# A change to a kernel

A Trainium2 kernel in raw Bass. Each change is traced through the code before it is run; then its result is given, and at the end why.

## The inputs

From the reference program:

~~~python
kernel_name = 'mk_seq_postln_d1_jaxref_r4_55e439'
~~~

The reference program's inputs, by name, type and shape:

~~~text
L0_attn_x: float32 [2, 2048, 256]
L0_attn_Wq: float32 [1024, 256]
L0_attn_Wk: float32 [1024, 256]
L0_attn_Wv: float32 [256, 256]
L0_attn_Wdl: float32 [192, 256]
L0_attn_Wdt: float32 [16, 256]
L0_attn_Wout: float32 [256, 256]
L0_attn_A_log: float32 [16]
L0_attn_dt_bias: float32 [16]
L0_attn_Lp: float32 [16, 12]
L0_attn_ln_g: float32 [256]
L0_attn_ln_b: float32 [256]
L0_ffn_wf: float32 [256, 256]
L0_ffn_uf: float32 [256, 256]
L0_ffn_bf: float32 [256]
L0_ffn_wi: float32 [256, 256]
L0_ffn_ui: float32 [256, 256]
L0_ffn_bi: float32 [256]
L0_ffn_wc: float32 [256, 256]
L0_ffn_uc: float32 [256, 256]
L0_ffn_bc: float32 [256]
L0_ffn_wo: float32 [256, 256]
L0_ffn_uo: float32 [256, 256]
L0_ffn_bo: float32 [256]
L0_ffn_in_c: float32 [256]
~~~

## The kernel

This version passes the check below. Parts that the changes do not touch are left out, as marked.

~~~python
import numpy as np
import concourse.bass as bass
from concourse import mybir
from contextlib import ExitStack
P = 128
F32 = mybir.dt.float32
F32R = mybir.dt.float32r
ALU = mybir.AluOpType
ACT = mybir.ActivationFunctionType
AX = mybir.AxisListType
H = 16
LV = 12
NL = LV + 1
NT = 4096
NC = NT // P
CB = 16
NSG = NC // 2
NG = 4 * NC
# ... lines 19 to 32 left out
STEPS = range(-3, NG + 13)
FIRST_FFN = NG - 1
SPLIT_AT = [NG - 16 + i for i in (0, 1, 2, 3, 4, 5, 6, 8)]
SPLIT = [0, 4, 1, 5, 2, 6, 3, 7]
def token_jobs(s):
    out = []
    for d, j in ((12, 7), (0, 0), (0, 1), (1, 2), (3, 8), (5, 3), (7, 4), (8, 5)):
        if j == 7 and s > NG - 12:
            d = 10
        n = s + 11 - d
        if n % 8 == 0 and (0 if j == 7 else 1) <= n // 8 < NSG:
            out.append((n // 8, j))
    return out
# ... lines 46 to 51 stand in the diff
    return (s - d) // 4 if s >= d and (s - d) % 4 == 0 and (s - d) // 4 < NC else None
def split_x_at(s):
    return (s + 13) // 8 if s % 8 == 3 and 2 <= (s + 13) // 8 < NSG else None
def misc_jobs(s):
# ... lines 56 to 63 stand in the diff
            out += [("state", ci, 0)]
    for sg, j in token_jobs(s):
        if j == 3:
            out += [("cgt", sg, 0)]
        if j == 5:
            out += [("cft", sg, 0)]
    for sg, j in token_jobs(s):
# ... lines 71 to 73 left out
MISC = {}
for _s in range(-4, NG):
    for _job in misc_jobs(_s) if _s > -4 else [("tok", 0, 0), ("tok", 0, 1), ("cgt", 0, 0), ("cft", 0, 0)]:
        MISC[_job] = (len(MISC) % 2, len(MISC) // 2)
INTER = {ci: n for n, ci in enumerate([c for c in range(NC) if c % CB])}
STATE = {ci: n for n, ci in enumerate([c for c in range(NC) if c % CB < CB - 1])}
MERGE = {ci: n for n, ci in enumerate([c for c in STATE if c % 4 == 3])}
def runs(cc):
    out = []
    for l in [l for l in range(4) if cc >> l & 1]:
        if out and out[-1][0] + out[-1][2] == l:
            out[-1][2] += 1
        else:
            out.append([l, bin(cc & (1 << l) - 1).count("1"), 1])
# ... lines 88 to 106 left out
EARLY = {NG - 5: ("t", 0, 0), NG - 4: ("x", 0, 0, 0, 0), NG - 3: ("t", 0, 1)}
FIRST_BIAS = NG - 6
# ... lines 109 to 111 left out
def units_at(s):
    n = s - FIRST_FFN
    if s in EARLY:
        return [EARLY[s]]
    return [] if n < 0 else [u for g in (GROUPS[n:] if s == STEPS[-1] else GROUPS[n:n + 1]) for u in g]
def program(nc, x, xT, wqk, wtok, wout, wffn, cst, bcv, fv, out):
    ctx = ExitStack()
# ... lines 119 to 124 stand in the diff
            return ctx.enter_context(nc.semaphore(name))
        banks = [ctx.enter_context(nc.psum_tensor(f"bank{i}", [P, 512], F32)) for i in range(8)]
        XP, YB, MB = banks[1:5], banks[5], banks[6:8]
        xs = sb("xs", [P, NC, 256])
        wH, wL = [sb(n, [P, 2, 2048], F32R) for n in ("wH", "wL")]
        wtH, wtL = [sb(n, [P, 2, 464], F32R) for n in ("wtH", "wtL")]
        xt = [sb(f"xt{i}", [P, 2, 256]) for i in range(2)]
        wo = sb("wo", [P, 2, 256])
        cs = sb("cs", [P, C_CT])
        bv = sb("bv", [P, B_END])
# ... lines 135 to 142 stand in the diff
        rs1 = sb("rs1", [P, 1])
        st2 = sb("st2", [P, 6])
        mv2 = sb("mv2", [P, 2])
        lr2 = sb("lr2", [P, 1])
        rs2 = sb("rs2", [P, 1])
        b0 = sb("b0", [P, 2, 3])
        c0H, c0L = [sb(n, [P, 2, 2], F32R) for n in ("c0H", "c0L")]
        mv3 = sb("mv3", [P, NC, 2])
        rs3 = sb("rs3", [P, NC])
        lr3 = sb("lr3", [P, NC])
        nm3 = sb("nm3", [P, NC])
        nb3 = sb("nb3", [P, NC])
# ... lines 155 to 175 left out
        KT = [KT0, sb1("KT1", [P, 8, 256])]
        Kt = sb1("Kt", [P, 1024])
        cB = [sb1(f"cB{i}", [P, 4, 2, 128]) for i in range(2)]
        zt = sb1("zt", [P, 4, 256])
        S = sb1("S", [P, 4, 4, 48])
# ... lines 181 to 183 left out
        W = sb1("W", [P, H, 128])
        zs = [sb1(f"zs{i}", [P, 256]) for i in range(2)]
        first.close()
        yT = [sb(f"yT{t}", [P, 2, 512]) for t in range(2)]
        ys = [[[sb(f"{n}{t}{i}", [P, 2, 512], F32R) for t in range(2)] for n in ("yH", "yL")] for i in range(2)]
        yH, yL = [[[ys[i][n][t] for i in range(2)] for t in range(2)] for n in range(2)]
        gb = [[sb(f"g{i}{n}", [P, 512]) for n in range(3)] for i in range(2)]
        c1 = [sb(f"c1{i}", [P, 2, 512]) for i in range(2)]
        c1H, c1L, c2H, c2L = [[sb(f"{n}{i}", [P, 2, 512], F32R) for i in range(2)] for n in ("c1H", "c1L", "c2H", "c2L")]
        cu = [sb(f"cu{i}", [P, 256]) for i in range(2)]
        hh = [sb(f"hh{i}", [P, 512]) for i in range(2)]
        st3 = sb("st3", [P, 4, 6])
        ident = cs[:, C_ID:C_ID + 128]
        c0 = fvs[:, 6:8]
        ring = [banks[0:3], [banks[3], banks[6], banks[7]]]
        wt0 = W[:, :, :].rearrange("p h t -> p (h t)")[:, 0:928].rearrange("p (k n) -> p k n", k=2)
        w0 = [t[:, :, :].rearrange("p m t -> p (m t)") for t in (QT[1], KT[1])]
        def kt(ap):
            return ap.rearrange("(k p) n -> p k n", p=P)
        xv = x.rearrange("(n p) d -> p n d", p=P)
        ov = out.rearrange("(t n p) d -> p t n d", t=2, p=P)
        l_wt, l_cst, l_wo, l_out, l_c = sem("l_wt"), sem("l_cst"), sem("l_wo"), sem("l_out"), sem("l_c")
        l_bv, l_b2 = sem("l_bv"), sem("l_b2")
# ... lines 207 to 216 stand in the diff
        a_wh, a_xh, a_ea, a_qk = sem("a_wh"), sem("a_xh"), sem("a_ea"), sem("a_qk")
        a_u, a_l1, a_lw, a_ln = sem("a_u"), sem("a_l1"), sem("a_lw"), sem("a_ln")
        a_dv, a_dec, a_coef = sem("a_dv"), sem("a_dec"), sem("a_coef")
        a_e = sem("a_e")
        a_wf, a_c0, a_yh, a_g = sem("a_wf"), sem("a_c0"), sem("a_yh"), sem("a_g")
        a_c1, a_c2, a_hh, a_nb, a_out = sem("a_c1"), sem("a_c2"), sem("a_hh"), sem("a_nb"), sem("a_out")
        d_own, d_wl, d_pre, d_abs = sem("d_own"), sem("d_wl"), sem("d_pre"), sem("d_abs")
        d_lp = sem("d_lp")
        d_gg, d_tm, d_ll = sem("d_gg"), sem("d_tm"), sem("d_ll")
        d_red, d_ct = sem("d_red"), sem("d_ct")
        d_w, d_yt, d_S = sem("d_w"), sem("d_yt"), sem("d_S")
# ... lines 228 to 234 stand in the diff
        g_wf, g_c0, g_c1l, g_c2l, g_hh, g_rs3 = [sem(n) for n in ("g_wf", "g_c0", "g_c1l", "g_c2l", "g_hh", "g_rs3")]
        m_free = [sem("m_free0"), sem("m_free1")]
        def wcol(n, mt=None):
            return slice(256 * n + 128 * mt, 256 * n + 128 * mt + 128) if mt is not None else slice(256 * n, 256 * n + 256)
        block = ctx.enter_context(nc.Block())
        @block.sync
        def _(e):
            def load_x(sg):
                e.dma_start(xs[:, 2 * sg:2 * sg + 2, :], xv[:, 2 * sg:2 * sg + 2, :]).then_inc(l_x[sg], 16)
            def load_xt(sg):
                e.dma_start(xt[sg % 2][:, :, :], kt(xT)[:, :, 256 * sg:256 * sg + 256]).then_inc(l_xt[sg % 2], 16)
            def load_wf(i):
                if i < 2:
                    e.wait_ge(g_xl, NSG - 2 + i)
# ... lines 249 to 252 left out
            def load_coefs(sg):
                m, u = MISC["cft", sg, 0]
                e.wait_ge(m_free[m], u + 1)
                e.dma_start(scr.rearrange("a l c t -> (a l) (c t)"), cT[:, :]).then_inc(l_sc, 16)
                e.wait_ge(l_sc, 16 * sg + 16)
                for c in range(2):
                    ci = 2 * sg + c
                    if ci in INTER:
                        if ci >= 2 and ci - 2 in INTER:
                            for h in range(2):
                                m, u = MISC["inter", ci - 2, h]
                                e.wait_ge(m_free[m], u + 1)
                        for a in range(8):
                            e.dma_start(cB[c][16 * a:16 * a + 16, :, :, :].rearrange("p l u t -> p (l u) t"),
# ... lines 267 to 278 stand in the diff
                    e.wait_ge(g_yl, t + 1)
                else:
                    e.wait_ge(d_yl, TURN[blk - 1, t] - 1)
                s4 = xscr[4 * c0:4 * c0 + 16, :, :].rearrange("g f (k j t) -> j f k g t", k=2, j=4)
                for j in range(4):
                    for k in range(2):
                        e.dma_start(yT[t][32 * j:32 * j + 32, k, :].rearrange("f (g t) -> f g t", g=16),
                                    s4[j, :, k, :, :]).then_inc(l_yT[t], 16)
# ... lines 287 to 308 left out
            for s in STEPS:
                for i in [i for i in range(8) if s == (NG - 20 if i < 2 else NG - 17 + i)]:
                    load_wf(i)
                for sg, j in token_jobs(s):
                    if j == 5:
                        load_coefs(sg)
                        if sg + 2 < NSG:
                            load_x(sg + 2)
                if (sg := split_x_at(s)) is not None and sg + 2 < NSG:
                    e.wait_ge(g_xl, sg)
                    load_xt(sg + 2)
                if s in (NG - 8, NG - 7):
# ... lines 321 to 326 stand in the diff
            for n in range(16):
                if n == 2:
                    for t in range(2):
                        load_turned(3, t)
                e.wait_ge(a_out, n + 1)
                if n == 15:
                    e.wait_ge(d_out, 1)
                e.dma_start(ov[:, :, n, :], xs[:, n:n + 17:16, :]).then_inc(l_out, 16)
# ... lines 335 to 337 left out
        def wf_landed(n):
            return 16 * (NSG // 2 + n // 2 + 1)
        @block.tensor
        def _(e):
            def mm(o, a, b, start=True, stop=True):
                return e.matmul(o, a, b, start=start, stop=stop)
            def tr(o, i):
                return e.transpose(o, i, ident)
# ... lines 346 to 349 left out
            def exponents(ci):
# ... lines 351 to 355 left out
                e.wait_ge(a_qk, min(4 * ci + 9, 8 * NSG))
# ... lines 357 to 362 left out
                m.then_inc(p_x, 1)
            def scores(ci, u):
                c, b = ci % 2, (ci // 2) % 2
                e.wait_ge(a_e, 4 * ci + 2 * u + 2)
                for n in range(8):
                    r, j, q = 64 * (n % 2), n // 2, 4 * u + n // 2
                    m = mm(XP[2 * u + n % 2][:, 128 * j:128 * j + 128], KT[b][r:r + 64, q, 128 * c:128 * c + 128],
                           QT[b][r:r + 64, q, 128 * c:128 * c + 128])
                m.then_inc(p_sc, 1)
            def weigh(ci, u):
                sg, c = ci // 2, ci % 2
                e.wait_ge(d_w, 4 * ci + 2 * u + 2)
                if u == 0:
                    m, n = MISC["tok", sg, c]
                    e.wait_ge(m_free[m], n + 1)
                    if ci:
                        e.wait_ge(d_oo, ci)
                    if ci == 0:
                        e.wait_ge(g_v0, 3)
                for k in range(2):
                    for n in range(4):
                        h = 8 * k + 4 * u + n
                        v = 192 * k + 48 * n + 16 * u
                        y = e.matmul(YB[32 * n:32 * n + 32, 128 * k:128 * k + 128], V[sg % 3][:, c, v:v + 32],
# ... lines 387 to 403 stand in the diff
                    e.wait_ge(d_S, MERGE[ci - 1] + 1)
                else:
                    m, u = MISC["state", ci - 1, 0]
                    e.wait_ge(m_free[m], u + 1)
                for k in range(2):
                    m, u = MISC["inter", ci, k]
                    e.wait_ge(m_free[m], u)
                for l, i, w in runs(cc):
                    for i in range(i, i + w):
                        for o in range(2):
                            for n in range(4):
                                for k in range(2):
                                    r = slice(64 * k, 64 * k + 64)
                                    t = e.matmul(MB[MISC["inter", ci, k][0]][32 * n:32 * n + 32, 128 * i:128 * i + 128],
# ... lines 418 to 422 left out
            def turn_coefs(sg):
                m, u = MISC["cft", sg, 0]
                e.wait_ge(a_coef, sg + 1)
                e.wait_ge(m_free[m], u)
                for c in range(2):
                    t = tr(MB[m][0:64, 128 * c:128 * c + 128], cf[:, c, :])
                t.then_inc(p_cf, 1)
            def state(ci):
# ... lines 431 to 440 stand in the diff
                        k = 64 * h
                        t = e.matmul(MB[m][k:k + 64, 16 * q:16 * q + 16], Kt[:, 128 * q + k:128 * q + k + 64],
                                     Vw[b][:, c, 128 * h + 16 * q:128 * h + 16 * q + 16], start=True, stop=True,
                                     tile_position=(0, k))
                t.then_inc(p_st, 1)
            def out_proj(ci):
                e.wait_ge(d_yt, ci + 1)
# ... lines 448 to 452 left out
            def decays(sg):
                m, u = MISC["cgt", sg, 0]
                e.wait_ge(d_gg, sg + 1)
                e.wait_ge(m_free[m], u)
                g2 = ng[:, :, 0, 0:H]
                mm(MB[m][:, 0:32], cs[:, C_TRI:C_TRI + 128], g2)
                mm(MB[m][:, 32:64], cs[:, C_ONE:C_ONE + 128], g2)
                for c in range(2):
                    t = mm(MB[m][:, 64 + 128 * c:192 + 128 * c], ng[:, c, :, :].rearrange("p q h -> p (q h)"),
                           cs[:, C_TRI:C_TRI + 128])
                t.then_inc(p_cg, 1)
            def first_tokens():
                e.wait_ge(l_xt[0], 16)
                e.wait_ge(d_lp, 1)
                for c in range(2):
                    m, u = MISC["tok", 0, c]
                    for k in range(2):
                        y = mm(MB[m][:, 0:464], xt[0][:, k, 128 * c:128 * c + 128], wt0[:, k, :], k == 0, k == 1)
                    y.then_inc(p_tok, 1)
            def first_project(j):
# ... lines 473 to 478 left out
                if j >= 2:
                    e.wait_ge(a_qk, j - 1)
# ... lines 481 to 485 left out
            def tokens(sg):
# ... lines 487 to 490 left out
                for c in range(2):
                    m, u = MISC["tok", sg, c]
                    if u:
                        e.wait_ge(m_free[m], u)
                    t = slice(128 * c, 128 * c + 128)
                    for k in range(2):
                        y = mm3(MB[m][:, 0:464], xH[b][:, k, t], xL[b][:, k, t], wtH[:, k, :], wtL[:, k, :], k == 0, k == 1)
                    y.then_inc(p_tok, 1)
            def project(sg, j):
# ... lines 500 to 507 left out
                if not project_bank(j):
                    e.wait_ge(a_qk, 8 * sg + (j - 1 if j % 4 == 1 else j))
# ... lines 510 to 517 left out
            def first_bias():
                e.wait_ge(a_qk, 8 * NSG)
# ... lines 520 to 528 left out
            def gate_x(blk, t, mt, n):
# ... lines 530 to 534 left out
                elif idx == 0 and n == 1:
                    e.wait_ge(d_w, 4 * NC)
                if n == 0:
                    if blk:
                        e.wait_ge(d_yl, TURN[blk, t] - 1)
                    else:
                        e.wait_ge(g_yl, t + 1)
                if idx == 1 and n:
                    e.wait_ge(m_free[n - 1], len([m for m, u in MISC.values() if m == n - 1]))
# ... lines 544 to 570 left out
            def outputs(n):
# ... lines 572 to 579 left out
                else:
                    e.wait_ge(d_oo, NC)
# ... lines 582 to 604 left out
                first_project(j)
            turn_coefs(0)
            for s in STEPS:
                ci, n = s // 4, s % 4
                if 0 <= ci < NC and n == 0:
                    exponents(ci)
                if (c1 := chunk_at(s, 4)) is not None:
# ... lines 612 to 619 stand in the diff
                        if ci in INTER:
                            inter(ci)
                if (c1 := chunk_at(s, 6)) is not None:
                    out_proj(c1)
                for sg, j in token_jobs(s):
                    if j == 3:
                        decays(sg)
                for sg, j in project_jobs(s):
                    project(sg, j)
                if n == 3 and ci in STATE:
# ... lines 630 to 648 left out
        def _(e):
            def act(o, i, f, **kw):
                return e.activation(o, i, f, **kw)
            def split_x(sg):
# ... lines 653 to 656 left out
                act(xH[i][:, :, :], xt[sg % 2][:, :, :], ACT.Copy).then_inc(a_xh, 1)
            def split_wq(i):
                e.wait_ge(l_wq[i], 32)
                c = slice(512 * i, 512 * i + 512)
                for k in range(2):
                    act(wH[:, k, c], w0[k][:, c], ACT.Copy).then_inc(a_wh, 1)
            def project(sg, j):
                n = 5 * (j % 2) if sg == 0 else project_bank(j)
                b, q = sg % 2, j % 2 == 0
                m0 = j if q else 8 + j - 1
                src = banks[n][:, :].rearrange("p (m t) -> p m t", m=2)
                e.wait_ge(p_proj, 8 * sg + j + 1)
                if sg == 1 and j == 0:
                    e.wait_ge(d_wl, 5)
# ... lines 671 to 676 stand in the diff
                    act(KT[b][:, m0 - 8:m0 - 6, :], src, ACT.Copy).then_inc(a_qk, 1)
            def tokens(sg, j):
                b = sg % 2
                if j == 0:
                    for c in range(2):
                        m, u = MISC["tok", sg, c]
                        e.wait_ge(d_pre, 2 * sg + c + 1)
                        if sg < 3 and c == 0:
                            e.wait_ge(g_v0, sg + 1)
                        if sg >= 3 and c == 0:
                            e.wait_ge(p_y, 4 * (sg - 3) + 4)
                        for u in range(2):
                            v = act(V[sg % 3][:, c, 192 * u:192 * u + 192].rearrange("p (n o d) -> p o n d", n=4, o=3)[:, 0:3:2],
                                    MB[m][:, 128 * u:128 * u + 128].rearrange("p (o n d) -> p o n d", o=2, n=4), ACT.Copy)
                        v.then_inc(m_free[m], 1)
# ... lines 692 to 701 left out
                if j == 4:
                    e.wait_ge(d_ll, sg + 1)
                    if sg >= 2:
                        m, u = MISC["state", max(c for c in STATE if c < 2 * sg - 2), 0]
                        e.wait_ge(m_free[m], u + 1)
# ... lines 707 to 721 left out
            def turn_coefs(sg):
                m, u = MISC["cft", sg, 0]
                e.wait_ge(p_cf, sg + 1)
                if sg >= 1:
                    e.wait_ge(l_sc, 16 * sg)
                act(cT[:, :], MB[m][0:64, 0:256], ACT.Copy).then_inc(m_free[m], 1)
            def exps(ci):
                e.wait_ge(p_x, ci + 1)
                if ci:
# ... lines 731 to 743 stand in the diff
                act(wH[:, :, wcol(SPLIT[i])], xt[i % 2][:, :, :], ACT.Copy).then_inc(a_wf, 1)
            def turn_block(blk, t):
                i = blk % 2
# ... lines 747 to 753 stand in the diff
                    act(yH[t][i][:, k, :], yT[t][:, k, :], ACT.Copy).then_inc(a_yh, 1)
            def gate(blk, t, mt, n):
                y, idx = blk % 2, 4 * blk + 2 * t + mt
                e.wait_ge(p_gate, 3 * idx + n + 1)
                if n == 0:
                    if idx == 0:
                        e.wait_ge(d_b0, 1)
# ... lines 761 to 772 left out
                if t == 0:
# ... lines 774 to 776 left out
                    act(c1H[y][:, mt, :], c1[y][:, mt, :], ACT.Copy).then_inc(a_c1, 1)
                else:
# ... lines 779 to 781 left out
                    act(c2H[y][:, mt, :], gb[mt][1][:, :], ACT.Copy).then_inc(a_c2, 1)
            def gate_h(h, n):
# ... lines 784 to 789 left out
                if n == 2:
                    e.wait_ge(d_c2, 8 + h)
                    act(c2H[1][:, 1, r], gb[1][1][:, r], ACT.Copy).then_inc(a_c2, 1)
# ... lines 793 to 796 left out
            def out_norm(n):
                e.wait_ge(g_rs3, n + 1)
                act(nb3[:, n:n + 17:16], nm3[:, n:n + 17:16], ACT.Copy, scale=-1.0).then_inc(a_nb, 1)
                e.wait_ge(a_nb, n + 1)
                for c in (n, n + 16) if n < 15 else (n,):
                    a = act(xs[:, c, :], xs[:, c, :], ACT.Identity, scale=rs3[:, c:c + 1], bias=nb3[:, c:c + 1])
# ... lines 803 to 807 left out
            act(wtH[:, :, :], wt0, ACT.Copy).then_inc(a_wh, 1)
# ... lines 809 to 825 left out
            turn_coefs(0)
            for s in STEPS:
                if 0 <= s < NG and s % 4 == 0:
                    exps(s // 4)
                if s == 0:
                    tokens(1, 1)
                if (sg := split_x_at(s)) is not None:
# ... lines 833 to 840 stand in the diff
                    if j == 5:
                        turn_coefs(sg)
                if s == -1:
                    tokens(1, 0)
                for sg, j in token_jobs(s):
                    if (sg, j) not in ((1, 0), (1, 1)):
                        tokens(sg, j)
# ... lines 848 to 864 left out
        def _(e):
            made = 0
            summed = {}
            def tt(o, a, b, op):
                return e.tensor_tensor(o, a, b, op)
            def stt(o, a, s, b, op0, op1):
                return e.scalar_tensor_tensor(out=o, in0=a, scalar=s, in1=b, op0=op0, op1=op1)
            def split_wq(i, n):
                c = slice(512 * i, 512 * i + 512)
                for k in range(2):
                    e.wait_ge(a_wh, 2 + 2 * n + k)
                    tt(wL[:, k, c], w0[k][:, c], wH[:, k, c], ALU.subtract).then_inc(d_wl, 1)
            def softplus(sg):
                nonlocal made
                e.wait_ge(a_lw, sg + 1)
                for a in (1.0, -1.0):
                    e.tensor_scalar(t1[:, :, :], (t2 if a > 0 else t1)[:, :, :], a, None, ALU.add).then_inc(d_own, 1)
                    made += 1
                    e.wait_ge(d_own, made)
                tt(t1[:, :, :], t1[:, :, :], t2[:, :, :], ALU.subtract).then_inc(d_own, 1)
                made += 1
                e.wait_ge(d_own, made)
                tt(t4[:, :, :], t4[:, :, :], t1[:, :, :], ALU.mult).then_inc(d_own, 1)
                made += 1
                e.wait_ge(d_own, made)
                tt(t3[:, :, :], t3[:, :, :], t4[:, :, :], ALU.subtract).then_inc(d_own, 1)
                made += 1
                e.wait_ge(d_own, made)
# ... lines 893 to 898 stand in the diff
                    hs = slice(8 * k + 4 * u, 8 * k + 4 * u + 4)
                    tt(W[:, hs, :], XP[2 * u + k][:, :].rearrange("p (h t) -> p h t", h=4), E[:, hs, :],
                       ALU.mult).then_inc(d_w, 1)
            def inter(ci):
                nonlocal made
                cc, c = ci % CB, ci % 2
                n = bin(cc).count("1")
                e.wait_ge(p_in, INTER[ci] + 1)
                e.wait_ge(l_cB[c], 128 * len([i for i in INTER if i <= ci and i % 2 == c]))
                for k in range(2):
                    m, u = MISC["inter", ci, k]
                    for l, i, w in runs(cc):
                        src = MB[m][:, 128 * i:128 * i + 128 * w].rearrange("p (l t) -> p l t", l=w)
# ... lines 912 to 915 left out
                        z = tt(o, src, cB[c][:, l:l + w, k, :], ALU.mult)
                    z.then_inc(m_free[m], 1)
                for k in range(2):
                    m, u = MISC["inter", ci, k]
                    e.wait_ge(m_free[m], u + 1)
                if n == 4:
                    tt(zt[:, 0:2, :], zt[:, 0:2, :], zt[:, 2:4, :], ALU.add).then_inc(d_own, 1)
                if n == 3:
                    tt(zt[:, 0, :], zt[:, 0, :], zt[:, 2, :], ALU.add).then_inc(d_own, 1)
# ... lines 925 to 927 left out
                if n > 1:
                    tt(zs[ci % 2][:, :], zt[:, 0, :], zt[:, 1, :], ALU.add).then_inc(d_own, 1)
                    made += 1
                summed[ci] = made
            def turn_y(ci):
                e.wait_ge(p_y, 2 * ci + 2)
                if ci:
                    e.wait_ge(p_op, ci)
                if ci in INTER:
                    e.wait_ge(d_own, summed[ci])
                    tt(yt[:, :], YB[:, 0:256], zs[ci % 2][:, :], ALU.add).then_inc(d_yt, 1)
                else:
                    e.tensor_copy(yt[:, :], YB[:, 0:256]).then_inc(d_yt, 1)
            def state(ci):
                nonlocal made
                cc, sg, c, b = ci % CB, ci // 2, ci % 2, (ci // 2) % 2
                nb, z = cc.bit_length(), ((cc + 1) & -(cc + 1)).bit_length() - 1
                def part(l):
                    return S[:, l, :, :].rearrange("p n (o d) -> p o n d", o=3)[:, 0:3:2]
                m, u = MISC["state", ci, 0]
# ... lines 948 to 952 left out
                if nb:
                    for o in range(2):
                        s4 = S[:, 0:nb, :, 32 * o:32 * o + 16]
                        tt(s4, s4, bc(dec[b][:, c, 4 * o:4 * o + 4], 1, nb).unsqueeze(3).broadcast_to([P, nb, 4, 16]),
                           ALU.mult).then_inc(d_own, 1)
                        made += 1
                    e.wait_ge(d_own, made)
                e.wait_ge(p_st, STATE[ci] + 1)
                src = MB[m][:, 0:128].rearrange("p (o n d) -> p o n d", o=2, n=4)
                if z == 0:
                    e.tensor_copy(part(0), src).then_inc(m_free[m], 1)
                else:
                    tt(part(z), src, part(0), ALU.add).then_inc(m_free[m], 1)
                for l in range(1, z):
                    if l == 1:
                        e.wait_ge(m_free[m], u + 1)
                    last = l == z - 1
                    tt(S[:, z, :, :], S[:, z, :, :], S[:, l, :, :], ALU.add).then_inc(d_S if last else d_own, 1)
# ... lines 971 to 975 left out
                else:
                    e.wait_ge(m_free[m], u + 1)
            def out_proj(ci):
# ... lines 979 to 982 left out
                tt(oo[:, :], YB[:, 256:512], xs[:, ci, :], ALU.add).then_inc(d_oo, 1)
                e.wait_ge(d_oo, ci + 1)
                e.bn_stats(st1[:, :], oo[:, :]).then_inc(d_own, 1)
# ... lines 986 to 988 left out
            def normalise(ci):
                nonlocal made
                e.wait_ge(g_rs1, ci + 1)
                if ci:
                    e.wait_ge(g_x1, ci)
                else:
                    e.wait_ge(l_b2, 32)
                stt(oo[:, :], oo[:, :], mv1[:, 0:1], bv[:, B_G:B_G + 256], ALU.subtract, ALU.mult).then_inc(d_own, 1)
                made += 1
                e.wait_ge(d_own, made)
                stt(oo[:, :], oo[:, :], rs1[:, 0:1], bv[:, B_B:B_B + 256], ALU.mult, ALU.add).then_inc(d_nn, 1)
# ... lines 1000 to 1017 stand in the diff
                if j == 0:
                    for c in range(2):
                        m, u = MISC["tok", sg, c]
                        e.wait_ge(p_tok, 2 * sg + c + 1)
                        tt(pre[:, c, :], MB[m][:, 256:464], bv[:, B_BI:B_BI + 208], ALU.add).then_inc(d_pre, 1)
                if j == 1:
                    e.wait_ge(d_pre, 2 * sg + 2)
                    stt(t1[:, :, :], pre[:, :, :], -1.0, pre[:, :, :], ALU.mult, ALU.max).then_inc(d_abs, 1)
                if j == 2 and sg == 1:
                    softplus(1)
                if j == 8:
                    if sg > 1:
                        e.wait_ge(g_sp, sg - 1)
                    stt(t3[:, :, :], pre[:, :, :], 0.0, t3[:, :, :], ALU.max, ALU.add).then_inc(d_own, 1)
# ... lines 1032 to 1037 left out
                    tt(ng[:, :, :, 0:H], bc(sp4[:, :, :, LV], 2, 4), eA[:, :].unsqueeze(1).unsqueeze(1).broadcast_to([P, 2, 4, H]),
                       ALU.mult).then_inc(d_gg, 1)
                    e.tensor_scalar(t1[:, :, :], t3[:, :, :], TINY, None, ALU.max).then_inc(d_tm, 1)
                    e.tensor_scalar(t4[:, :, :], pre[:, :, :], LN2_64, 0.0, ALU.add, ALU.min).then_inc(d_own, 1)
                    made += 1
                if j == 3:
                    m, u = MISC["cgt", sg, 0]
# ... lines 1045 to 1048 left out
                    e.tensor_copy(cgt[:, :], MB[m][:, 0:320]).then_inc(m_free[m], 1)
                if j == 4:
                    m, u = MISC["cgt", sg, 0]
                    cg = cgt[:, 0:32].rearrange("p (c h) -> p c h", c=2)
                    tot = cgt[:, 32:64].rearrange("p (c h) -> p c h", c=2)
                    e.wait_ge(m_free[m], u + 1)
# ... lines 1055 to 1058 left out
                    tt(dcol[:, :, :], cg, tot, ALU.subtract).then_inc(d_own, 1)
                    made += 1
                    tt(t2[:, :, :], t2[:, :, :], t4[:, :, :], ALU.add).then_inc(d_own, 1)
# ... lines 1062 to 1064 left out
                    tt(ll[:, :, :].rearrange("p c (h l) -> p (c h) l", l=NL), t2v, bc(cgt[:, 0:32], 2, NL),
                       ALU.subtract).then_inc(d_ll, 1)
            def turn_levels(ci):
# ... lines 1068 to 1076 left out
                if ci >= 2:
                    e.wait_ge(p_x, ci - 1)
                e.wait_ge(d_own, made)
                e.transpose(CT[c][:, :], C[:, :, :].rearrange("p h l -> p (h l)")).then_inc(d_ct, 1)
            def first_bias():
                e.wait_ge(p_b0, 1)
                tt(b0[:, :, :].rearrange("p m n -> p (m n)"),
                   banks[0][:, 0:12].rearrange("p (n t) -> p n t", t=2)[:, :, 0], fvs[:, 0:6], ALU.add).then_inc(d_b0, 1)
            def turn_block(blk, t):
                i = blk % 2
                for k in range(2):
                    e.wait_ge(a_yh, 2 * TURN[blk, t] + k + 1)
                    y = tt(yL[t][i][:, k, :], yT[t][:, k, :], yH[t][i][:, k, :], ALU.subtract)
                y.then_inc(d_yl, 1)
            def cells(blk, t, mt):
# ... lines 1092 to 1094 left out
                tt(gb[i][1][:, :], gb[i][1][:, :], gb[i][2][:, :], ALU.mult).then_inc(d_own, 1)
                made += 1
                if t == 0:
# ... lines 1098 to 1101 left out
                    stt(c1[y][:, mt, :], gb[i][0][:, :], c0[:, mt:mt + 1], gb[i][1][:, :], ALU.mult,
                        ALU.add).then_inc(d_c1, 1)
                else:
                    tt(gb[i][0][:, :], gb[i][0][:, :], c1[y][:, mt, :], ALU.mult).then_inc(d_own, 1)
                    made += 1
                    e.wait_ge(d_own, made)
                    tt(gb[i][1][:, :], gb[i][0][:, :], gb[i][1][:, :], ALU.add).then_inc(d_c2, 1)
                    if blk == 3:
                        e.wait_ge(a_c2, 2 * blk + mt + 1)
                        tt(c2L[y][:, mt, :], gb[i][1][:, :], c2H[y][:, mt, :], ALU.subtract).then_inc(d_c2l, 1)
            def cells_h(h):
# ... lines 1113 to 1116 left out
                tt(i, i, c, ALU.mult).then_inc(d_own, 1)
                tt(f, f, c1[1][:, 1, r], ALU.mult).then_inc(d_own, 1)
                made += 2
                e.wait_ge(d_own, made)
                tt(i, f, i, ALU.add).then_inc(d_c2, 1)
                e.wait_ge(a_c2, 8 + h)
                tt(c2L[1][:, 1, r], i, c2H[1][:, 1, r], ALU.subtract).then_inc(d_c2l, 1)
            def outputs(n):
# ... lines 1125 to 1129 left out
                tt(cu[i][:, :], Ba[:, 0:256], bv[:, B_BO:B_BO + 256], ALU.add).then_inc(d_y[0], 1)
# ... lines 1131 to 1134 left out
                tt(h3, Bb[:, :].rearrange("p (t n) -> p t n", t=2), bc(cu[i][:, :], 1, 2), ALU.add).then_inc(d_y[1], 1)
            def out_stats(n):
# ... lines 1137 to 1140 left out
                else:
                    e.wait_ge(a_hh, n + 1)
                    dst = xs[:, n:n + 17:16, :]
                    tt(dst, dst, hh[i][:, :].rearrange("p (t n) -> p t n", t=2), ALU.add).then_inc(d_own, 1)
                    made += 1
                    e.wait_ge(d_own, made)
                for t in range(2):
                    e.bn_stats(st3[:, 2 * i + t, :], xs[:, n + 16 * t, :]).then_inc(d_own, 1)
# ... lines 1149 to 1152 left out
            def last_norm():
                e.wait_ge(g_rs3, 16)
                e.tensor_scalar(xs[:, 31, :], xs[:, 31, :], mv3[:, 31, 0:1], rs3[:, 31:32], ALU.subtract,
                                ALU.mult).then_inc(d_out, 1)
            e.wait_ge(l_wt, 16)
            e.wait_ge(l_bv, 16)
            tt(wt0[:, :, 256:464], wt0[:, :, 256:464], bc(bv[:, B_LP:B_LP + 208], 1, 2), ALU.mult).then_inc(d_lp, 1)
            tokens(0, 0)
            tokens(0, 1)
            e.wait_ge(a_wh, 1)
            tt(wtL[:, :, :], wt0, wtH[:, :, :], ALU.subtract).then_inc(d_wl, 1)
            softplus(0)
            tokens(0, 8)
            split_wq(0, 0)
            tokens(0, 3)
            tokens(0, 4)
# ... lines 1169 to 1174 stand in the diff
                    weights(s // 4, s % 4 - 1)
                if NG - 8 <= s < NG and s % 4 == 1:
                    weights(s // 4, 0)
                    weights(s // 4, 1)
                for sg, j in token_jobs(s - 1):
                    if j == 5 or j == 7 and sg < NSG - 1:
                        turn_levels(2 * sg + (j - 5) // 2)
                if s == NG - 7:
                    turn_levels(NC - 1)
# ... lines 1184 to 1203 left out
                if 0 <= s < NG and s % 4 == 1 and s // 4 in INTER:
                    inter(s // 4)
                if 0 <= s < NG and s % 4 == 3 and s // 4 in STATE:
                    state(s // 4)
                for sg, j in token_jobs(s):
                    tokens(sg, j)
                if (ci := chunk_at(s, 8)) is not None:
                    normalise(ci)
                if (ci := chunk_at(s, 9)) is not None:
                    outer_stats(ci)
# ... lines 1214 to 1219 stand in the diff
            def tt(o, a, b, op):
                return e.tensor_tensor(o, a, b, op)
            def split_x(sg):
                e.wait_ge(a_xh, sg)
                if sg >= 3:
                    e.wait_ge(p_proj, 8 * (sg - 2) + 8)
                i = sg % 2
                tt(xL[i][:, :, :], xt[sg % 2][:, :, :], xH[i][:, :, :], ALU.subtract).then_inc(g_xl, 1)
            def softplus(sg):
                nonlocal made
                e.wait_ge(a_lw, sg + 1)
                e.tensor_scalar(t1[:, :, :], t2[:, :, :], 1.0, None, ALU.add).then_inc(g_own, 1)
                made += 1
                e.wait_ge(g_own, made)
                e.tensor_scalar(t1[:, :, :], t1[:, :, :], -1.0, None, ALU.add).then_inc(g_own, 1)
                made += 1
                e.wait_ge(g_own, made)
                tt(t1[:, :, :], t1[:, :, :], t2[:, :, :], ALU.subtract).then_inc(g_own, 1)
                made += 1
                e.wait_ge(g_own, made)
                tt(t4[:, :, :], t4[:, :, :], t1[:, :, :], ALU.mult).then_inc(g_own, 1)
                made += 1
                e.wait_ge(g_own, made)
                tt(t3[:, :, :], t3[:, :, :], t4[:, :, :], ALU.subtract).then_inc(g_sp, 1)
            def decayed_values(sg):
# ... lines 1245 to 1247 left out
                for c in range(2):
                    m, u = MISC["tok", sg, c]
                    e.wait_ge(m_free[m], u + 1)
                if sg >= 2:
                    e.wait_ge(p_st, STATE[max(c for c in STATE if c < 2 * sg - 2)] + 1)
                for c in range(2):
                    for u in range(2):
                        w = tt(Vw[b][:, c, 128 * u:128 * u + 128].rearrange("p (o n d) -> p o n d", o=2, n=4),
                               V[sg % 3][:, c, 192 * u:192 * u + 192].rearrange("p (n o d) -> p o n d", n=4, o=3)[:, 0:3:2],
                               bc(dv[:, c, 8 * u:8 * u + 8].rearrange("p (o n) -> p o n", o=2), 3, 16), ALU.mult)
                w.then_inc(g_vw, 1)
            def levels(sg, c):
                ci = 2 * sg + c
                if ci >= 2:
                    e.wait_ge(p_x, ci - 1)
                m, u = MISC["cgt", sg, 0]
                e.wait_ge(m_free[m], u + 1)
                tt(AT[c][:, :, :], cs[:, C_AT:C_AT + 512].rearrange("p (j s) -> p j s", j=4),
                   bc(cgt[:, 64 + 128 * c:192 + 128 * c], 1, 4), ALU.add).then_inc(g_at, 1)
# ... lines 1267 to 1271 left out
                tt(prod[:, :, :, :], bc(l3[:, :, 0:4], 2, 8),
                   bc(cs[:, C_M8:C_M8 + 32].rearrange("p (s l) -> p s l", l=4), 1, H), ALU.add).then_inc(g_prod, 1)
            def root(rs, lr, var, done):
                nonlocal made
                n = list(var.shape)[1]
                tt(lr, var, cs[:, C_EPS:C_EPS + 1].broadcast_to([P, n]), ALU.add).then_inc(g_own, 1)
                made += 1
                e.wait_ge(g_own, made)
                tt(rs, lr, cs[:, C_HALF:C_HALF + 1].broadcast_to([P, n]), ALU.pow).then_inc(done, 1)
            def gates(blk, t, mt):
                y = blk % 2
                if t == 0:
# ... lines 1284 to 1286 left out
                    tt(c1L[y][:, mt, :], c1[y][:, mt, :], c1H[y][:, mt, :], ALU.subtract).then_inc(g_c1l, 1)
                elif blk < 3:
# ... lines 1289 to 1291 left out
                    tt(c2L[y][:, mt, :], gb[mt][1][:, :], c2H[y][:, mt, :], ALU.subtract).then_inc(g_c2l, 1)
            def outputs(n):
                e.wait_ge(a_hh, n + 1)
                dst = xs[:, n:n + 17:16, :]
                tt(dst, dst, hh[n % 2][:, :].rearrange("p (t n) -> p t n", t=2), ALU.add).then_inc(g_hh, 1)
# ... lines 1297 to 1300 left out
            for n, i in enumerate((1, 3)):
# ... lines 1302 to 1306 left out
                for k in range(2):
                    e.wait_ge(a_wh, 6 + 2 * n + k)
                    tt(wL[:, k, c], w0[k][:, c], wH[:, k, c], ALU.subtract).then_inc(g_wl, 1)
            decayed_values(0)
            for s in STEPS:
                if s == NG - 12:
                    e.wait_ge(a_c0, 1)
                    tt(c0L[:, :, :], bc(c0, 2, 2), c0H[:, :, :], ALU.subtract).then_inc(g_c0, 1)
                for u in units_at(s):
# ... lines 1316 to 1319 left out
                    elif u[0] == "t" and u[1] == 0:
                        for k in range(2):
                            e.wait_ge(a_yh, 2 * u[2] + k + 1)
                            y = tt(yL[u[2]][0][:, k, :], yT[u[2]][:, k, :], yH[u[2]][0][:, k, :], ALU.subtract)
                        y.then_inc(g_yl, 1)
                    elif u[0] == "o":
                        if u[1] < 16 and u[1] not in (13, 15):
                            outputs(u[1])
                        if 0 <= u[1] - 1 < 16:
# ... lines 1329 to 1334 left out
                            tt(nm3[:, r], mv3[:, r, 0], rs3[:, r], ALU.mult).then_inc(g_rs3, 1)
# ... lines 1336 to 1341 left out
                    if j == 2 and sg > 1:
                        softplus(sg)
                    if j == 5:
                        decayed_values(sg)
                    if j in (5, 7):
                        levels(sg, (j - 5) // 2)
                if (ci := chunk_at(s, 8)) is not None:
# ... lines 1349 to 1355 stand in the diff
                if s in SPLIT_AT:
                    i = SPLIT_AT.index(s)
                    c = wcol(SPLIT[i])
                    e.wait_ge(a_wf, i + 1)
                    tt(wL[:, :, c], xt[i % 2][:, :, :], wH[:, :, c], ALU.subtract).then_inc(g_wf, 1)
def constants():
    c = np.zeros((P, C_END), np.float32)
# ... lines 1363 to 1391 left out
def kernel(**a):
# ... lines 1393 to 1416 left out
    aps = [nc.dram_tensor("in_" + k, v.shape, F32, kind="ExternalInput").ap() for k, v in data.items()]
    aps.append(nc.dram_tensor("out_0", (NT, 256), F32, kind="ExternalOutput").ap())
# ... lines 1419 to 1421 left out
~~~

## The check

Each version is built for the chip and then run in the instruction-level simulator with its race detector on. The run must end, and the outputs must be finite and agree with the reference within bounds. A version can fail by a data race, a semaphore race, a deadlock, NaN or inf, wrong values, a read of memory that it has not written, or a refusal by the build. The simulator fills memory that was never written with NaN and refuses most reads of bytes that still belong to an earlier tile.

## Change 1, to the kernel above

~~~diff
--- before.py
+++ after.py
@@ -46,6 +46,12 @@
 def project_jobs(s):
     sg, j = (s + 9) // 8, (s + 9) % 8
     return [(sg, j)] if 1 <= sg < NSG else []
+def key_jobs(s):
+    out = []
+    for d, q in ((7, 0), (4, 1), (3, 2), (0, 3)):
+        if (s + d) % 8 == 0 and 1 <= (s + d) // 8 < NSG:
+            out.append(((s + d) // 8, q))
+    return out
 def project_bank(j):
     return 1 if j % 4 == 0 else 0
 def chunk_at(s, d):
@@ -56,8 +62,6 @@
     out = []
     if 0 <= s < NG:
         ci, cc = s // 4, (s // 4) % CB
-        if s % 4 == 0 and cc < CB - 1:
-            out += [("keys", ci, 0), ("keys", ci, 1)]
         if s % 4 == 1 and cc:
             out += [("inter", ci, 0), ("inter", ci, 1)]
         if s % 4 == 3 and cc < CB - 1:
@@ -119,6 +123,7 @@
     with ctx:
         scr = nc.dram_tensor("scr", (8, 8, 2, 128), F32, kind="Internal").ap()
         xscr = nc.dram_tensor("xscr", (4 * NC, 32, 256), F32, kind="Internal").ap()
+        kscr = nc.dram_tensor("kscr", (4 * NSG, 32, 2048), F32, kind="Internal").ap()
         def sb(name, shape, dt=F32):
             return ctx.enter_context(nc.sbuf_tensor(name, shape, dt))
         def sem(name):
@@ -135,8 +140,8 @@
         fvs = sb("fvs", [P, 8])
         yt = sb("yt", [P, 256])
         oo = sb("oo", [P, 256])
-        x1 = sb("x1", [P, 256])
-        tx = [sb(f"tx{i}", [P, 256]) for i in range(2)]
+        tx = sb("tx", [P, 256])
+        kx = sb("kx", [P, 512])
         st1 = sb("st1", [P, 6])
         mv1 = sb("mv1", [P, 2])
         lr1 = sb("lr1", [P, 1])
@@ -207,10 +212,11 @@
         l_wq = [sem(f"l_wq{i}") for i in range(4)]
         l_xt = [sem(f"l_xt{i}") for i in range(2)]
         l_sc, l_cB = sem("l_sc"), [sem("l_cB0"), sem("l_cB1")]
-        l_tx, l_yT = [sem("l_tx0"), sem("l_tx1")], [sem("l_yT0"), sem("l_yT1")]
+        l_tx, l_yT = sem("l_tx"), [sem("l_yT0"), sem("l_yT1")]
+        l_kx, l_k0, l_Kt = sem("l_kx"), sem("l_k0"), sem("l_Kt")
         l_x = [sem(f"l_x{i}") for i in range(NSG)]
         p_tok, p_proj, p_cg = sem("p_tok"), sem("p_proj"), sem("p_cg")
-        p_sc, p_x, p_y, p_kt = sem("p_sc"), sem("p_x"), sem("p_y"), sem("p_kt")
+        p_sc, p_x, p_y = sem("p_sc"), sem("p_x"), sem("p_y")
         p_in, p_st, p_op, p_cf = sem("p_in"), sem("p_st"), sem("p_op"), sem("p_cf")
         g_v0, g_s0 = sem("g_v0"), sem("g_s0")
         p_b0, p_gate, p_o = sem("p_b0"), sem("p_gate"), sem("p_o")
@@ -228,7 +234,7 @@
         d_oo, d_mv1, d_nn, d_mv2, d_x2 = [sem(n) for n in ("d_oo", "d_mv1", "d_nn", "d_mv2", "d_x2")]
         d_b0, d_y, d_c1, d_c2 = sem("d_b0"), [sem("d_y0"), sem("d_y1")], sem("d_c1"), sem("d_c2")
         d_c2l, d_mv3, d_out = sem("d_c2l"), sem("d_mv3"), sem("d_out")
-        d_tx, d_yl, g_yl = sem("d_tx"), sem("d_yl"), sem("g_yl")
+        d_tx, d_yl, g_yl, d_kx = sem("d_tx"), sem("d_yl"), sem("g_yl"), sem("d_kx")
         g_xl, g_sp, g_vw = sem("g_xl"), sem("g_sp"), sem("g_vw")
         g_own, g_wl, g_at, g_prod, g_ng = [sem(n) for n in ("g_own", "g_wl", "g_at", "g_prod", "g_ng")]
         g_rs1, g_x1, g_rs2 = sem("g_rs1"), sem("g_x1"), sem("g_rs2")
@@ -267,12 +273,25 @@
                                         scr[a, :, c, :].partition_broadcast(16)).then_inc(l_cB[c], 16)
             def store_turned(ci):
                 e.wait_ge(d_tx, ci + 1)
-                e.dma_start(xscr[4 * ci:4 * ci + 4, :, :].rearrange("i f c -> (i f) c"), tx[ci % 2][:, :]).then_inc(
-                    l_tx[ci % 2], 16)
+                e.dma_start(xscr[4 * ci:4 * ci + 4, :, :].rearrange("i f c -> (i f) c"), tx[:, :]).then_inc(l_tx, 16)
+            def store_keys(sg, q):
+                e.wait_ge(d_kx, 4 * sg + q + 1)
+                src, done = (kx[:, :], l_kx) if sg else (W[:, 4 * q:4 * q + 4, :].rearrange("p h t -> p (h t)"), l_k0)
+                e.dma_start(kscr[4 * sg:4 * sg + 4, :, 512 * q:512 * q + 512].rearrange("i t c -> (i t) c"),
+                            src).then_inc(done, 16)
+            def load_keys(ci):
+                sg, c = ci // 2, ci % 2
+                e.wait_ge(l_kx, 64 * sg) if sg else e.wait_ge(l_k0, 64)
+                if STATE[ci]:
+                    e.wait_ge(p_st, STATE[ci])
+                for j in range(4):
+                    b = 128 * c + 32 * j
+                    e.dma_start(Kt[32 * j:32 * j + 32, :].rearrange("t (q i f) -> t q i f", q=8, i=4),
+                                kscr[4 * sg:4 * sg + 4, :, :].rearrange("i t (q b) -> t q i b", q=8)[:, :, :, b:b + 32]
+                                ).then_inc(l_Kt, 16)
             def load_turned(blk, t):
                 c0 = 16 * t + 4 * blk
-                for i in range(2):
-                    e.wait_ge(l_tx[i], 16 * (c0 // 2 + 2))
+                e.wait_ge(l_tx, 16 * (c0 + 4))
                 if blk == 0:
                     e.wait_ge(p_proj, 8 * NSG)
                 elif blk == 1:
@@ -321,6 +340,14 @@
                     load_turned(0, s - NG + 8)
                 if (ci := chunk_at(s, 11)) is not None:
                     store_turned(ci)
+                for q in range(4) if s == -2 else ():
+                    store_keys(0, q)
+                for sg, q in key_jobs(s):
+                    store_keys(sg, q)
+                if 0 <= s < NG and s % 8 == 3 and s // 4 + 1 in STATE:
+                    load_keys(s // 4 + 1)
+                if 0 <= s < NG and s % 8 == 0 or s == -1:
+                    load_keys(max(s, 0) // 4)
                 if s in (NG - 2, NG + 5):
                     for t in range(2):
                         load_turned(1 if s < NG else 2, t)
@@ -387,17 +414,6 @@
                                      W[:, h, :], start=u == 0 and k == 0, stop=u == 1,
                                      tile_position=(0, 32 * n), skip_group_check=True)
                 y.then_inc(p_y, 1)
-            def keys(ci):
-                c, b = ci % 2, (ci // 2) % 2
-                if c == 0:
-                    e.wait_ge(a_qk, 8 * (ci // 2) + 8)
-                for n in range(2):
-                    m, u = MISC["keys", ci, n]
-                    if u:
-                        e.wait_ge(m_free[m], u)
-                    for q in range(4):
-                        t = tr(MB[m][:, 128 * q:128 * q + 128], KT[b][:, 4 * n + q, 128 * c:128 * c + 128])
-                    t.then_inc(p_kt, 1)
             def inter(ci):
                 cc, c, b = ci % CB, ci % 2, (ci // 2) % 2
                 if ci - 1 in MERGE:
@@ -431,10 +447,7 @@
                 sg, c, b = ci // 2, ci % 2, (ci // 2) % 2
                 m, u = MISC["state", ci, 0]
                 e.wait_ge(m_free[m], u)
-                km, ku = MISC["keys", ci, 0]
-                e.wait_ge(m_free[km], ku + 1)
-                km, ku = MISC["keys", ci, 1]
-                e.wait_ge(m_free[km], ku + 1)
+                e.wait_ge(l_Kt, 64 * (STATE[ci] + 1))
                 e.wait_ge(g_vw, sg + 1)
                 for q in range(8):
                     for h in range(2):
@@ -612,8 +625,6 @@
                     weigh(c1, 0)
                     weigh(c1, 1)
                 if 0 <= ci < NC:
-                    if n == 0 and ci in STATE:
-                        keys(ci)
                     if n == 1:
                         scores(ci, 0)
                         scores(ci, 1)
@@ -671,6 +682,8 @@
                     e.wait_ge(g_wl, 4)
                 if sg >= 2 and j == 0:
                     e.wait_ge(p_sc, 4 * (sg - 2) + 4)
+                if sg >= 2 and j == 1:
+                    e.wait_ge(d_kx, 4 * (sg - 2) + 4)
                 if q:
                     act(QT[b][:, m0:m0 + 2, :], src, ACT.Copy, scale=0.125).then_inc(a_qk, 1)
                 else:
@@ -731,13 +744,6 @@
                     e.wait_ge(d_w, 4 * ci)
                 for q in range(4):
                     act(E[:, :, 32 * q:32 * q + 32], XP[q][:, :].rearrange("p (h t) -> p h t", h=H), ACT.Exp).then_inc(a_e, 1)
-            def keys(ci):
-                for n in range(2):
-                    m, u = MISC["keys", ci, n]
-                    e.wait_ge(p_kt, 2 * STATE[ci] + n + 1)
-                    if ci - 1 in STATE and n == 0:
-                        e.wait_ge(p_st, STATE[ci - 1] + 1)
-                    act(Kt[:, 512 * n:512 * n + 512], MB[m][:, :], ACT.Copy).then_inc(m_free[m], 1)
             def split_ffn(i):
                 e.wait_ge(l_xt[i % 2], wf_landed(i))
                 e.wait_ge(p_proj, 8 * (NSG - 1) + i + 1)
@@ -747,7 +753,7 @@
                 e.wait_ge(l_yT[t], 128 * (blk + 1))
                 if blk == 0:
                     e.wait_ge(p_in, INTER[NC - 3] + 1)
-                    e.wait_ge(p_kt, 2 * STATE[NC - 3] + 2)
+                    e.wait_ge(d_kx, 4 * NSG - 4)
                 if blk >= 2:
                     e.wait_ge(p_o, 2 * (4 * (blk - 2) + 4))
                 for k in range(2):
@@ -833,8 +839,6 @@
                     split_x(sg)
                 if s == NG - 12:
                     act(c0H[:, :, :], bc(c0, 2, 2), ACT.Copy).then_inc(a_c0, 1)
-                if 0 <= s < NG and s % 4 == 0 and s // 4 in STATE:
-                    keys(s // 4)
                 for sg, j in project_jobs(s):
                     project(sg, j)
                 for sg, j in token_jobs(s):
@@ -893,6 +897,8 @@
             def weights(ci, u):
                 e.wait_ge(p_sc, 2 * ci + u + 1)
                 e.wait_ge(a_e, 4 * ci + 4)
+                if ci == 0:
+                    e.wait_ge(l_k0, 64)
                 if ci:
                     e.wait_ge(p_y, 2 * ci + u - 1)
                 for k in range(2):
@@ -1000,18 +1006,28 @@
             def outer_stats(ci):
                 nonlocal made
                 e.wait_ge(g_x1, ci + 1)
-                e.bn_stats(st2[:, :], x1[:, :]).then_inc(d_own, 1)
+                e.bn_stats(st2[:, :], xs[:, ci, :]).then_inc(d_own, 1)
                 made += 1
                 e.wait_ge(d_own, made)
                 e.bn_aggr(mv2[:, :], st2[:, :]).then_inc(d_mv2, 1)
             def outer_norm(ci):
                 e.wait_ge(g_rs2, ci + 1)
-                e.tensor_scalar(xs[:, ci, :], x1[:, :], mv2[:, 0:1], rs2[:, 0:1], ALU.subtract, ALU.mult).then_inc(d_x2, 1)
+                e.tensor_scalar(xs[:, ci, :], xs[:, ci, :], mv2[:, 0:1], rs2[:, 0:1], ALU.subtract, ALU.mult).then_inc(d_x2, 1)
             def turn_result(ci):
                 e.wait_ge(d_x2, ci + 1)
-                if ci >= 2:
-                    e.wait_ge(l_tx[ci % 2], 16 * (ci // 2))
-                e.transpose(tx[ci % 2][:, :], xs[:, ci, :]).then_inc(d_tx, 1)
+                if ci:
+                    e.wait_ge(l_tx, 16 * ci)
+                e.transpose(tx[:, :], xs[:, ci, :]).then_inc(d_tx, 1)
+            def turn_keys(sg, q):
+                e.wait_ge(a_qk, 8 * sg + 2 * q + 2)
+                src = KT[sg % 2][:, 2 * q:2 * q + 2, :].rearrange("p m t -> p (m t)")
+                if sg == 0:
+                    o = W[:, 4 * q:4 * q + 4, :].rearrange("p h t -> p (h t)")
+                else:
+                    o = kx[:, :]
+                    if sg > 1 or q:
+                        e.wait_ge(l_kx, 16 * (4 * (sg - 1) + q))
+                e.transpose(o, src).then_inc(d_kx, 1)
             def tokens(sg, j):
                 nonlocal made
                 b = sg % 2
@@ -1169,6 +1185,9 @@
             turn_levels(0)
             split_wq(2, 1)
             for s in STEPS:
+                if s == -2:
+                    for q in range(4):
+                        turn_keys(0, q)
                 if (ci := chunk_at(s, 5)) is not None:
                     turn_y(ci)
                 if 0 <= s < NG - 8 and s % 4 in (1, 2):
@@ -1214,6 +1233,8 @@
                 if (ci := chunk_at(s, 11)) is not None:
                     outer_norm(ci)
                     turn_result(ci)
+                for sg, q in key_jobs(s):
+                    turn_keys(sg, q)
         @block.gpsimd
         def _(e):
             made = 0
@@ -1349,7 +1370,7 @@
                     e.wait_ge(d_nn, ci + 1)
                     if ci % 2 == 0:
                         e.wait_ge(l_x[ci // 2], 16)
-                    tt(x1[:, :], oo[:, :], xs[:, ci, :], ALU.add).then_inc(g_x1, 1)
+                    tt(xs[:, ci, :], oo[:, :], xs[:, ci, :], ALU.add).then_inc(g_x1, 1)
                 if (ci := chunk_at(s, 9)) is not None:
                     e.wait_ge(d_mv2, ci + 1)
                     root(rs2[:, :], lr2[:, :], mv2[:, 1:2], g_rs2)
~~~

### Trace

**Step 1. The hunks, in order.**
- New `key_jobs(s)` lists (sg, quarter) pairs at s = 8sg−7, 8sg−4, 8sg−3 and 8sg.
- `misc_jobs` loses two `keys` entries per STATE chunk, so the MISC use numbers change.
- New DRAM `kscr` (64, 32, 2048).
- `x1` and two `tx` become one `tx` (1 KiB) and `kx` (2 KiB).
- `l_tx` becomes one semaphore. `l_kx`, `l_k0`, `l_Kt` and `d_kx` are new; `p_kt` goes.
- Sync: `store_turned`, `store_keys`, `load_keys`, the `load_turned` wait, and calls in the step loop.
- PE: `keys` is removed, and `state` waits on `l_Kt`.
- ACT: `keys` is removed; `project` waits on `d_kx` at j == 1; `turn_block` waits on `d_kx`.
- DVE: `weights(0)` waits on `l_k0`; `outer_stats` and `outer_norm` use `xs`; one `tx`; `turn_keys` is new.
- Pool: the residual sum goes to `xs[:, ci, :]`.

**Step 2. MISC.** Two entries leave together, so every remaining job keeps its parity and therefore its bank. Use numbers are taken from the same table on all sides, and the relative order of inter, state, cgt, cft and tok is untouched. No new bank order arises.

**Step 3. Space.** Three 1 KiB buffers go, and 1 + 2 KiB arrive before the overlay. The persistent total is unchanged, and so is the overlay of `yT` and `ys` on the first-phase buffers.

**Step 4. Is the layout right?** The DVE transposes 32×32 blocks. So kscr[4sg+i, t, 256m+32B+f] = KT[32i+f, m, 32B+t]. `load_keys` writes Kt[32j+t, 128q+32i+f] from kscr[4sg+i, t, 256q+128c+32j+f] = KT[32i+f, q, 128c+32j+t]. That is the full transpose the PE used to give. In `Kt`, only dim 0 steps partitions. Layout holds.

**Step 5. `turn_keys` against KT.** Job j = 2q+1 writes KT rows 2q and 2q+1 and brings `a_qk` to 8sg+2q+2, exactly the value waited for. For overwriting, `project(sg,1)` waits for `d_kx` 4(sg−2)+4: 4 for sg = 2, and 56 for sg = 15. Later odd j follow it on ACT. Closed.

**Step 6. `turn_keys(0,q)` writes W, where `wt0` lies (928 columns).** The printed readers are the PE's `first_tokens`, passed by DVE `tokens(0,0)` through `e.wait_ge(p_tok, 2 * sg + c + 1)` for both c; ACT's `wtH` copy, passed by `a_wh` 1; and DVE itself. `weights(0)` then waits `l_k0` 64 before replacing W, so the four stores have read it.

**Step 7. kx and tx.** For (1,1) the wait is l_kx ≥ 16, for (2,0) 64, and for (15,3) 16·59 = 944. Each transpose waits for every earlier store, so one buffer suffices. `tx` waits l_tx ≥ 16·ci the same way. `load_turned` for c0 = 0 needs 64, and for c0 = 16 needs 320; both are stored well before s = 120.

**Step 8. Residual in `xs`.** Pool adds after `d_nn`, DVE reads after `g_x1` ci+1, and `outer_norm` goes in place after `g_rs2`. `out_proj(ci)` read `xs` on DVE before `normalise(ci)`, and `d_nn` carries that order to Pool. Closed.

**Step 9. The overlay at the tail.** `turn_block` for blk 0 waits d_kx ≥ 4·16−4 = 60, that is all of sg 14, whose keys sit in KT[0]. KT[1] for sg 15 is read up to d_kx 64. Over KT[1] ACT first writes `c1H[0]`, behind its wait on `d_c1`, which DVE raises on compute later than `turn_keys(15, 3)`; sync also waits l_kx ≥ 960 in `load_keys(30)` at s = 120, before it issues block 1's loads, and ACT waits those through `l_yT`. Closed.

**Step 10. Trips of `load_keys`.** The calls are:
`if 0 <= s < NG and s % 8 == 3 and s // 4 + 1 in STATE: load_keys(s // 4 + 1)`
`if 0 <= s < NG and s % 8 == 0 or s == -1: load_keys(max(s, 0) // 4)`
- s = −1: ci = 0.
- s = 0: 0 <= 0 and 0 % 8 == 0, so ci = 0 again.
- s = 3: ci = 1. s = 8: ci = 2. s = 11: ci = 3.
- s = 59: ci = 15, not in STATE, skipped. s = 64: ci = 16.
- s = 120: ci = 30, the last. s = 123: ci = 31, skipped.

Chunk 0 is loaded twice: 31 loads stand against 30 entries in STATE.

**Step 11. Does anything separate the two loads of chunk 0?** Inside `load_keys(0)`, `e.wait_ge(l_k0, 64)` is already true the second time. `if STATE[ci]:` is false because STATE[0] = 0, so no `p_st` wait is made. Nothing on sync waits on `l_Kt`. The printed waits of step 0 on sync are about other buffers. Both groups of four DMAs write the same bytes of `Kt`. The Trainium skill's page on DMA says that two DMAs through the same queue are not ordered, and only the completion semaphore orders them. This is an unordered write after write.

**Step 12. What follows at the reader.** `state(0)` waits `l_Kt, 64 * (STATE[ci] + 1)` = 64, while eight DMAs can bring 128. The wait can be met by a mix of both groups, and PE reads `Kt` while the second group may still be writing. `state(1)` waits 128, which the duplicate of chunk 0 already supplies. So PE may read `Kt` before or while `load_keys(1)` writes it, and chunk 1 may use chunk 0's keys. Every later wait is one load early too.

**Step 13. Is there a hang instead?** `load_keys(1)` needs p_st ≥ 1 from `state(0)`, which needs nothing later from sync. The surplus only makes waits easier. At s = −2 the stores wait d_kx 4, which needs a_qk 8 from the first projections. No cycle is seen.

**Step 14. Weighing.** The earliest fault is the pair of unordered writes to `Kt` at s = −1 and s = 0, certain on every schedule. Next is the `Kt` read by `state(0)` against the second group, with the ambiguous `l_Kt` wait beside it (a semaphore race). Wrong values for chunk 1 onward come last. The forecast is a data race on `Kt`, with the semaphore race as the nearest alternative.

Verdict before the run: it fails with a data race (chance of passing: 4 in 100).

### Result

The version failed with a data race.

~~~text
RaceCondition: Single-core race (core 0)
WRITE(Kt) without proper synchronization with prior op WRITE(Kt) that updates l_Kt to 16, but this WRITE only waited on l_Kt >= 0. Both are SDMA packets (numbered per (queue, engine) ring, over the whole run, in the order their producers registered them): prior is packets on HWDGE queue of SP (qSPDynamicHW) engines 0,1,2,3,4,5,6,7,8,9,10,11,12,13,14,15 (#35 on engine 0); current is packets on HWDGE queue of SP (qSPDynamicHW) engines 0,1,2,3,4,5,6,7,8,9,10,11,12,13,14,15 (#39 on engine 0): same ring (engine 0), but no packet from #35 up to (not including) #39 carries DMB or WB, and a bit on the [cut]
Prior Instruction I-96 :  SP DMACopy wait:S[l_k0]>=64 out=[dt.float32@Kt_set:[[1024, 32], [32, 32], [1, 32]]] in=[dt.float32@kscr_set:[[256, 256], [65536, 4], [1, 32]]] queue=qSPDynamicHW mode=Copy oob_is_err=True cce_op=AluOpType.bypass single_packet=False ant_dge_precooked=False  update:S[l_Kt]+=16
Current Instruction I-101 :  SP DMACopy wait:S[l_k0]>=64 out=[dt.float32@Kt_set:[[1024, 32], [32, 32], [1, 32]]] in=[dt.float32@kscr_set:[[256, 256], [65536, 4], [1, 32]]] queue=qSPDynamicHW mode=Copy oob_is_err=True cce_op=AluOpType.bypass single_packet=False ant_dge_precooked=False  update:S[l_Kt]+=16
~~~

## Trying a fix

Steps 10 and 11 found this: `load_keys(0)` runs at s = -1 and again at s = 0. I-96 and I-101 are `Kt` writes from those two groups, four DMAs apart (#35 and #39), both behind only `l_k0` >= 64, with `l_Kt` >= 0 between them. The message is cut within its ring note.

~~~diff
--- before.py
+++ after.py
@@ -347,5 +347,5 @@
                 if 0 <= s < NG and s % 8 == 3 and s // 4 + 1 in STATE:
                     load_keys(s // 4 + 1)
-                if 0 <= s < NG and s % 8 == 0 or s == -1:
+                if 0 < s < NG and s % 8 == 0 or s == -1:
                     load_keys(max(s, 0) // 4)
                 if s in (NG - 2, NG + 5):
~~~

Chunk 0 is now loaded once, at s = -1, so 31 loads become 30, one per STATE entry, and `l_Kt` matches 64 * (STATE[ci] + 1). Each later load waits for the previous state's `p_st`. No buffer or semaphore is added. The risk is a second fault that the early stop hid, most likely in the overlay at the tail or in an order that the removed `keys` waits used to carry through left-out lines. Chance of passing: 77 in 100.

The patched version passed the check.

The pass confirms that the doubled trip was the fault and that no second one stood behind it in the simulator; the patched version was not run on a chip. The patch cures it and keeps the early load of chunk 0 at s = -1. Making the second condition `0 <= s < NG and s % 8 == 0` alone would also leave one load, giving up that early start. In the cause, #35 and #39 number packets on engine 0, not DMAs.

## Why change 1 failed

The skill's DMA page gives the deciding rule: sharing a queue and an engine does not order two DMAs' writes, only a wait on the first one's completion does. Before the change, ACT's `keys(ci)` filled `Kt` once per chunk, under `s % 4 == 0`, and `state` waited on `m_free` for both halves. Its `p_st` guard was skipped for chunk 0 too, harmlessly, since that trip came once.

The doubled write alone carries equal bytes; the surplus on `l_Kt` can harm a chip. Increments from both groups can bring it to 64 before either group has landed in full, so `state(0)` could read a half-written `Kt`, and `state(1)` could use chunk 0's keys or a half-written `Kt`.

The trace in hindsight. The forecast was right, by the real cause. Steps 10 and 11 decided it: the hand-run trips gave chunk 0 at both s = −1 and s = 0, and the second call was found to have no effective wait. Recounted: 17 even-chunk calls and 14 odd ones make 31 loads against 30 STATE entries; `state(1)` waits 64·2 = 128; the last `kx` wait is 16·59 = 944; `load_keys(30)` waits 960.

The second fault, `l_Kt` running one load ahead in step 12, goes with the same line, so the patched version does not have it. That pass also settles, for the simulator only, the doubts closed in steps 2 to 9 on layout, `W`, `kx`, `tx`, `xs` and the overlay. Steps 6 and 11 rested partly on left-out lines.

To carry over. When a prefetch gets a special first trip ahead of a periodic condition, list the index each trip yields around the seam and count the loads against the consumer's semaphore target. A reuse guard skipped for index 0 leaves a repeated first load unordered, unless another wait orders it.
